# A change to a kernel

A Trainium2 kernel in raw Bass. Each change is traced through the code before it is run; then its result is given, and at the end why.

## The inputs

From the reference program:

~~~python
kernel_name = 'mk_adaln_attn_ffn_d1_seqx_r8_5a3939'
~~~

The reference program's inputs, by name, type and shape:

~~~text
x: float32 [32, 32, 512]
itok_B_0_30: int32 [32]
itok_B_0_7: int32 [32]
L0_cond_weights: float32 [32, 32, 32]
L0_attn_wq: float32 [512, 512]
L0_attn_wk: float32 [512, 512]
L0_attn_wv: float32 [512, 512]
L0_attn_wo: float32 [512, 512]
L0_cond2_W: float32 [512, 512]
L0_cond2_Wr: float32 [8, 512]
L0_cond2_A: float32 [8, 16, 512]
L0_cond2_B: float32 [8, 512, 16]
L0_ffn_up: float32 [16, 32, 128]
L0_ffn_down: float32 [16, 128, 32]
L0_ffn_perm: int32 [512]
~~~

## The kernel

This version passes the check below. Parts that the changes do not touch are left out, as marked.

~~~python
from contextlib import ExitStack
import numpy as np
import concourse.bass as bass
from concourse import mybir
F32 = mybir.dt.float32
F32R = mybir.dt.float32r
I32 = mybir.dt.int32
U32 = mybir.dt.uint32
BF16 = mybir.dt.bfloat16
ALU = mybir.AluOpType
ACT = mybir.ActivationFunctionType
AX_X = mybir.AxisListType.X
P = 128
B, T, D = 32, 32, 512
NH, HD = 32, 16
E, R = 8, 16
FH, FD, FM = 16, 32, 128
LANG_BIAS, SCALING = 5.0, 2.0
KC = D // P
TILES = B * T // P
BT = P // T
GT = 2
G = TILES // GT
N = GT * P
HC = P // HD
HG = HC // 2
XS = 2
MASKED = -1.0e30
NEVER = -3.0e38
_AT = {}
_W = 0
for _name, _n in [("ident", P), ("cos", T), ("sin", T), ("causal", T), ("head", HG), ("seq", BT),
                  ("pos", 1), ("expert", E), ("expert16", E)]:
    _AT[_name] = (_W, _W + _n)
    _W += _n
CW = _W
def constants():
    p = np.arange(P)
    c = np.zeros((P, CW), np.float32)
    def put(name, v):
        c[:, _AT[name][0]:_AT[name][1]] = v
# ... lines 42 to 46 left out
    put("cos", np.cos(by_row))
    put("sin", np.where((p % HD < HD // 2)[:, None], -np.sin(by_row), np.sin(by_row)))
    put("causal", np.where(np.arange(T)[None] <= (p % T)[:, None], 0.0, MASKED))
    put("head", (p // HD % HG)[:, None] == np.arange(HG)[None])
    put("seq", (p // T)[:, None] == np.arange(BT)[None])
    put("pos", (p % T)[:, None])
    put("expert", np.arange(E)[None])
    put("expert16", np.arange(E)[None] + 16)
    return c
def build(nc, x, xT, who, wcond, wq, wk, wv, wo, w2b, wr, wa, up, down, perm, consts, cols, rows, out):
    ctx = ExitStack()
    with ctx:
        def sb(name, shape, dt=F32):
            return ctx.enter_context(nc.sbuf_tensor(name, shape, dt))
        def sem(name):
            return ctx.enter_context(nc.semaphore(name))
        WT = {n: sb(f"{n}T", [P, 2, KC, D], F32R) for n in ("wq", "wk", "wv", "wo", "w2")}
# ... lines 64 to 70 left out
        xs = sb("xs", [P, XS, GT, D])
        wg = sb("wg", [P, TILES, T])
        wbd = sb("wbd", [P, GT, BT, T])
        xc = sb("xc", [P, 2, KC, N], F32R)
        qr = sb("qr", [P, KC, N])
        kr = sb("kr", [P, KC, N])
        rot = sb("rot", [P, 2, N])
        kbd = sb("kbd", [P, GT, KC, BT, HG * T])
        vz = sb("vz", [P, 3, NH // 2, 3 * HD])
        pr = sb("pr", [P, 5, NH // 2, T])
        pbd = sb("pbd", [P, 2, NH // 2, BT, T])
        x1 = sb("x1", [P, 2, KC, N], F32R)
        xt = sb("xt", [P, 2, KC, N])
# ... lines 84 to 92 left out
        def rows_of(tile):
            return tile.rearrange("p (c k) -> p c k", c=KC)
# ... lines 95 to 99 left out
        WB = D + P
# ... lines 101 to 108 left out
        def rot_of(g, i):
            return rot_odd if g == 0 and i % 2 else rot[:, :, :]
        def ropes_to(g, i):
            return 4 * g + i if g else min(i + 1, 3)
        kbd_pbd = [kbd[:, i, :, :, :].rearrange("p c b k -> p (c b k)").rearrange("p (h b t) -> p h b t", b=BT, t=T)
                   for i in range(2)]
        def pbd_of(g, t, i):
            return kbd_pbd[i] if (g, t) == (G - 1, 1) else pbd[:, i, :, :, :]
        def pT(i):
            return pr[:, (i - 1) % 5, :, :]
# ... lines 119 to 124 left out
        def cut(*shape):
            n = int(np.prod(shape))
            v = small[:, _s[0]:_s[0] + n]
            _s[0] += n
            return v if len(shape) == 1 else v.rearrange("p (a b) -> p a b", a=shape[0])
        mx, sm = cut(4, NH // 2), cut(4, NH // 2)
        langf = cut(TILES)
# ... lines 132 to 137 left out
        ids = sb("ids", [P, 3, TILES], I32)
        def con(name):
            return cst[:, _AT[name][0]:_AT[name][1]]
        ident = con("ident")
        BANKS = {"A": 2, "S": 2, "F": 4}
        rings = {r: [ctx.enter_context(nc.psum_tensor(f"ps_{r}{i}", [P, 512], F32)) for i in range(n)]
# ... lines 144 to 146 left out
        def A(g, k):
            return "A", 8 * g + k
        def S_at(g):
            return 8 * g - 2 if g else 0
        def S_scores(g, i):
            return "S", S_at(g) + i
        def PVi(g, t):
            return "S", S_at(g) + 4 + (2 if g else 1) * t
        def S_down(g, h):
            return "S", S_at(g + 1) + (5 + 2 * h if g + 1 < G else h)
        F_AT = {}
        def f_fill(*names):
            for name in names:
                F_AT[name] = len(F_AT)
        f_fill(("w2", 0), ("w2", 1), ("w2", 2), ("b", 0), ("w2", 3))
        def f_ffn(g):
            f_fill((g, "LR"), (g, "LH"), (g, "W", 0), (g, "LT"), (g, "W", 1), (g, "GTR"))
            f_fill(*((g, "UP", r, j) for r in range(2) for j in range(4)))
# ... lines 165 to 170 left out
        def Fi(*name):
            return "F", F_AT[name]
        def vz_of(g, t):
            return vz[:, (GT * g + t) % 3, :, :]
        def prep(name, k=0):
            return Fi(name, k)
        def wait_rope(eng, g, i):
            if (g, i) == (0, 3):
                eng.wait_ge(roped_v, 1)
            else:
                eng.wait_ge(roped, ropes_to(g, i))
        def wait_kbd(eng, g, t, c):
            s = (kbd_v, kbd_p)[c % 2] if g else (kbd_p, kbd_v)[c // 2]
            eng.wait_ge(s, 4 * g + 2 * t + (c // 2 if g else c % 2) + 1)
        COND, Q, K_, V = 0, 2, 4, 6
        def bank(item):
            r, n = item
            return rings[r][n % BANKS[r]]
        def wait_free(eng, item):
            r, n = item
            if n >= BANKS[r]:
                eng.wait_ge(free[r][n % BANKS[r]], n // BANKS[r])
        def wait_full(eng, item):
            r, n = item
            eng.wait_ge(full[r][n % BANKS[r]], n // BANKS[r] + 1)
        def wait_read(eng, item):
            r, n = item
            eng.wait_ge(free[r][n % BANKS[r]], n // BANKS[r] + 1)
        W_AT = {"wq": 0, "wk": 2, "wv": 4, "wo": 6, "a": 8, "r": 9}
        def wait_w(eng, name, n=2):
            if name == "wo":
                eng.wait_ge(wo_lo, n)
            else:
                eng.wait_ge(w_lo, W_AT[name] + n - (2 if name in ("a", "r") else 0))
        def wait_scored(eng, n):
            tile, c = n // KC, n % KC
            if c == KC - 1:
                wait_full(eng, S_scores(tile // GT, 2 * (tile % GT) + 1))
            else:
                eng.wait_ge(scored, (KC - 1) * tile + c + 1)
        def wait_pv(eng, n):
            tile, c = n // 4, n % 4
            if c == 3:
                wait_full(eng, PVi(tile // GT, tile % GT))
            else:
                eng.wait_ge(pv_done, 3 * tile + c + 1)
        def s_full(item):
            return full[item[0]][item[1] % BANKS[item[0]]]
        def s_free(item):
            return free[item[0]][item[1] % BANKS[item[0]]]
        d_x = [sem(f"d_x{g}") for g in range(G)]
        d_cst, d_ids, d_permc = sem("d_cst"), sem("d_ids"), sem("d_permc")
        d_w = {n: sem(f"d_{n}") for n in ("wq", "wk", "wv", "wo", "w2b", "a", "r")}
        d_seq, d_rows = sem("d_seq"), sem("d_rows")
        d_wq2 = sem("d_wq2")
        d_xt = [sem(f"d_xt{g}") for g in range(G)]
        d_x1 = [sem(f"d_x1_{g}") for g in range(G)]
        d_up, d_dn, d_wg, d_wgs = sem("d_up"), sem("d_dn"), sem("d_wg"), sem("d_wgs")
        w_hi, w_lo, wo_lo = sem("w_hi"), sem("w_lo"), sem("wo_lo")
        d_out = [sem(f"d_out{g}") for g in range(G)]
        idx_ready = sem("idx_ready")
        setup = sem("setup")
        wbd_ready = sem("wbd_ready")
        vz_zero = sem("vz_zero")
        prep_hi = sem("prep_hi")
        rows_ready = sem("rows_ready")
        d_cols, unperm_ready, y_hi = sem("d_cols"), sem("unperm_ready"), sem("y_hi")
        xc_hi = sem("xc_hi")
        rot_shuf, rot_sin, roped = sem("rot_shuf"), sem("rot_sin"), sem("roped")
        rot_v, roped_v = sem("rot_v"), sem("roped_v")
        kbd_v, kbd_p, scored = sem("kbd_v"), sem("kbd_p"), sem("scored")
        maxed, exped = sem("maxed"), sem("exped")
        mask_ready = sem("mask_ready")
        summed, recip, normed, turned = sem("summed"), sem("recip"), sem("normed"), sem("turned")
        pbd_zero, pbd_a, pv_done = sem("pbd_zero"), sem("pbd_a"), sem("pv_done")
        pbd_v, kbd_zero = sem("pbd_v"), sem("kbd_zero")
        o_hi = sem("o_hi")
        x1_hi, x1_low = sem("x1_hi"), sem("x1_low")
        gstep, gex_ready = sem("gstep"), sem("gex_ready")
        gap, gexp = sem("gap"), sem("gexp")
        hg_hi, hg_ready = sem("hg_hi"), sem("hg_ready")
        x_d = x.rearrange("(g t b) c d -> g (b c) t d", g=G, t=GT)
        out_d = out.rearrange("(g c p) n -> g p c n", g=G, p=P)
        w_d = {"wq": wq, "wk": wk, "wv": wv, "wo": wo}
        block = ctx.enter_context(nc.Block())
        @block.sync
        def _(sp):
            def load_x(g):
                sp.dma_start(xs[:, g % XS, :, :], x_d[g]).then_inc(d_x[g], 16)
            def load_xt(g):
                sp.dma_start(xt[:, g % 2, :, :], xT[g]).then_inc(d_xt[g], 16)
            def load_w(name):
                sp.dma_start(raw[name], w_d[name].rearrange("(c p) k -> p c k", p=P)).then_inc(d_w[name], 16)
            sp.dma_start(cst[:, :], consts).then_inc(d_cst, 16)
            wq_rows = wq.rearrange("(c p) k -> p c k", p=P)
            sp.dma_start(raw["wq"][:, 0:2, :], wq_rows[:, 0:2, :]).then_inc(d_w["wq"], 16)
            load_x(0)
            sp.dma_start(raw["wq"][:, 2:4, :], wq_rows[:, 2:4, :]).then_inc(d_wq2, 16)
            sp.wait_ge(d_wg, 16 * GT)
            load_w("wk")
            load_w("wv")
            sp.wait_ge(d_seq, 16)
            sp.dma_start(rows, seq_rows).then_inc(d_rows, 16)
            load_x(1)
            sp.wait_ge(d_rows, 16)
            sp.dma_start(wg[:, GT:TILES, :],
                         rows.rearrange("(t b) (c d) -> (b c) t d", b=BT, c=T)[:, GT:TILES, :]).then_inc(d_wgs, 16)
            wait_w(sp, "wk")
            load_w("wo")
            sp.dma_start(raw_a, wa.rearrange("(c p) k -> p c k", p=P)).then_inc(d_w["a"], 16)
            sp.dma_start(upw[:, :, :], up).then_inc(d_up, 16)
            sp.dma_start(dn[:, :, :], down).then_inc(d_dn, 16)
            wait_full(sp, A(0, COND + 1))
            load_x(2)
            load_xt(0)
            wait_w(sp, "wv")
            with nc.allow_non_contiguous_dma(reason="the router's eight columns, once"):
                sp.dma_start(raw_r, wr.rearrange("(c p) k -> p c k", p=P)).then_inc(d_w["r"], 16)
            wait_full(sp, prep("w2", KC - 1))
            load_xt(1)
            wait_full(sp, A(1, COND + 1))
            load_x(3)
            wait_full(sp, A(2, COND + 1))
            sp.dma_start(col_no, cols).then_inc(d_cols, 16)
            for g in range(G - 1):
                for i in range(2):
                    wait_read(sp, Fi(g, "WO", i))
                sp.dma_start(out_d[g], xt[:, g % 2, :, :]).then_inc(d_x1[g], 16)
                if g + 2 < G:
                    sp.wait_ge(d_x1[g], 16)
                    sp.wait_ge(x1_low, 2 * g + 2)
                    load_xt(g + 2)
            for i in range(2):
                at = slice(2 * i, 2 * i + 2)
                wait_read(sp, Fi(G - 1, "UN", i))
                sp.dma_start(out_d[G - 1][:, at, :], xt[:, (G - 1) % 2, at, :]).then_inc(d_out[G - 1], 16)
            for g in range(G):
                sp.wait_ge(d_out[g], 16 * KC if g < G - 1 else 16 * 2)
        @block.gpsimd
        def _(pool):
            pool.memset(vz[:, :, :, :], 0.0).then_inc(vz_zero, 1)
            def cond_rows(t):
                pool.indirect_dma_start(out=wg[:, t, :], out_offset=None,
                                        in_=wcond.rearrange("s c d -> (s c) d"),
                                        in_offset=bass.IndirectOffsetOnAxis(ap=idx[:, t:t + 1], axis=0)
                                        ).then_inc(d_wg, 16)
            def cond_seqs():
                pool.indirect_dma_start(out=seq_rows, out_offset=None,
                                        in_=wcond.rearrange("s c d -> s (c d)"),
                                        in_offset=bass.IndirectOffsetOnAxis(
                                            ap=ids[0:B, 2, 0:1].bitcast(U32), axis=0)
                                        ).then_inc(d_seq, 16)
            def perm_rows():
                for c in range(KC):
                    pool.indirect_dma_start(out=raw_w2b[c], out_offset=None, in_=w2b,
                                            in_offset=bass.IndirectOffsetOnAxis(
                                                ap=permc[:, c:c + 1].bitcast(U32), axis=0)
                                            ).then_inc(d_w["w2b"], 16)
            def rope(g, i):
                dst = (qr, kr)[i // 2][:, 2 * (i % 2):2 * (i % 2) + 2, :].rearrange("p c (b d) -> p (c b) d", d=T)
                rv = rot_of(g, i).rearrange("p c (b d) -> p (c b) d", d=T)
                pool.wait_ge(rot_shuf, ropes_to(g, i))
                pool.tensor_tensor(rv, rv, con("sin").unsqueeze(1).to_broadcast([P, 2 * N // T, T]),
                                   ALU.mult).then_inc(rot_sin, 1)
                pool.wait_ge(rot_sin, ropes_to(g, i))
                wait_read(pool, A(g, (Q, K_)[i // 2] + i % 2))
                pool.tensor_tensor(dst, dst, rv, ALU.add).then_inc(roped, 1)
            def k_blocks(g, t, c):
                n = 8 * g + 4 * t + c
                wait_rope(pool, g, 2 + c // 2)
                if g == 0 and t == 1:
                    wait_full(pool, prep("w2", KC - 1))
                if g:
                    wait_scored(pool, n - GT * KC)
                kv = kr[:, c, P * t:P * t + P].rearrange("p (b s) -> p b s", b=BT)
                pool.tensor_tensor(
                    kbd[:, t, c, :, :].rearrange("p b (h s) -> p b h s", h=HG),
                    kv.unsqueeze(2).to_broadcast([P, BT, HG, T]),
                    con("head").unsqueeze(1).unsqueeze(3).to_broadcast([P, BT, HG, T]),
                    ALU.mult).then_inc(kbd_p, 1)
            def kbd_zeros(t):
                wait_full(pool, S_scores(G - 1, 2 * t + 1))
                pool.memset(kbd[:, t, :, :, :], 0.0).then_inc(kbd_zero, 1)
            def wo_los():
                for h in range(2):
                    rows = slice(2 * h, 2 * h + 2)
                    pool.wait_ge(w_hi, W_AT["wo"] + h + 1)
                    pool.tensor_tensor(WT["wo"][:, 1, rows, :], raw["wo"][:, rows, :],
                                       WT["wo"][:, 0, rows, :].bitcast(F32), ALU.subtract).then_inc(wo_lo, 1)
            def add_rows(g):
                pool.wait_ge(rows_ready, G - 1)
                pool.wait_ge(d_x1[g], 16)
                for c in range(KC):
                    wait_read(pool, S_down(g, c // 2))
                    pool.indirect_dma_start(out=out, out_offset=bass.IndirectOffsetOnAxis(
                                                ap=row_at[:, g, c:c + 1], axis=0),
                                            in_=y[:, c, :], in_offset=None, compute_op=ALU.add
                                            ).then_inc(d_out[g], 16)
            def norm(g, i):
                n = 4 * g + i
                pool.wait_ge(recip, n + 1)
                pool.tensor_tensor(pr[:, i, :, :], pr[:, i, :, :],
                                   mx[:, i, :].unsqueeze(2).to_broadcast([P, NH // 2, T]),
                                   ALU.mult).then_inc(normed, 1)
            pool.wait_ge(idx_ready, 1)
            cond_rows(0)
            cond_rows(1)
            pool.wait_ge(d_ids, 16)
            cond_seqs()
            pool.memset(pbd[:, 1, :, :, :], 0.0).then_inc(pbd_zero, 1)
            pool.wait_ge(d_permc, 16)
            pool.wait_ge(d_w["wk"], 16)
            perm_rows()
            for i in range(3):
                rope(0, i)
            for t in range(GT):
                for c in range(2):
                    k_blocks(0, t, c)
            wait_w(pool, "wq")
            pool.memset(pbd[:, 0, :, :, :], 0.0).then_inc(pbd_zero, 1)
            for g in range(G):
                if g == G - 1:
                    kbd_zeros(0)
                norm(g, 0)
                norm(g, 1)
                if g == G - 1:
                    kbd_zeros(1)
                if g == 0:
                    wo_los()
                if g + 1 < G:
                    rope(g + 1, 0)
                norm(g, 2)
                norm(g, 3)
                if g + 1 < G:
                    for i in range(1, 4):
                        rope(g + 1, i)
                    for t in range(GT):
                        k_blocks(g + 1, t, 1)
                        k_blocks(g + 1, t, 3)
                if g:
                    add_rows(g - 1)
        @block.tensor
        def _(pe):
            def mm3(dst, hi_l, lo_l, hi_r, lo_r, start, stop, skip=False):
                pe.matmul(dst, hi_l, hi_r, start=start, stop=False, skip_group_check=skip)
                pe.matmul(dst, hi_l, lo_r, start=False, stop=False, skip_group_check=skip)
                return pe.matmul(dst, lo_l, hi_r, start=False, stop=stop, skip_group_check=skip)
            def prep_w2(k):
                it = prep("w2", k)
                wait_free(pe, it)
                for c in range(KC):
                    last = pe.transpose(bank(it)[:, P * c:P * c + P], raw_w2b[c][:, P * k:P * k + P], ident)
                last.then_inc(s_full(it), 1)
            def prep_b():
                it = prep("b")
                wait_free(pe, it)
                for c in range(KC):
                    last = pe.transpose(bank(it)[:, P * c:P * c + P], raw_w2b[c][:, D:WB], ident)
                last.then_inc(s_full(it), 1)
            def cond(g, t):
                pe.wait_ge(d_x[g], 16)
                pe.wait_ge(wbd_ready, g + 1)
                it = A(g, COND + t)
                wait_free(pe, it)
                for c in range(KC):
                    last = pe.matmul(bank(it)[:, P * c:P * c + P], xs[:, g % XS, t, P * c:P * c + P],
                                     wbd[:, t, :, :], start=True, stop=True)
                last.then_inc(s_full(it), 1)
            def qk(g, name, first, i):
                W = WT[name]
                if name == "wq" and i == 0:
                    for t in range(GT):
                        wait_read(pe, A(g, COND + t))
                it = A(g, first + i)
                wait_free(pe, it)
                for h in range(2):
                    c = 2 * i + h
                    for k in range(KC):
                        if g == 0 and c == 0 and k % 2 == 0:
                            wait_w(pe, name, k // 2 + 1)
                        last = mm3(bank(it)[:, N * h:N * h + N],
                                   W[:, 0, k, P * c:P * c + P], W[:, 1, k, P * c:P * c + P],
                                   xc[:, 0, k, :], xc[:, 1, k, :], k == 0, k == KC - 1)
                last.then_inc(s_full(it), 1)
            def v(g, t):
                it = A(g, V + t)
                wait_free(pe, it)
                W = WT["wv"]
                for k in range(KC):
                    last = mm3(bank(it)[:, :], xc[:, 0, k, P * t:P * t + P], xc[:, 1, k, P * t:P * t + P],
                               W[:, 0, k, :], W[:, 1, k, :], k == 0, k == KC - 1)
                last.then_inc(s_full(it), 1)
            def scores(g, t):
                its = [S_scores(g, 2 * t + r) for r in range(2)]
                if g == 0 and t == 0:
                    pe.wait_ge(mask_ready, 2)
                for it in its:
                    wait_free(pe, it)
                    pe.matmul(bank(it)[:, :], ident_b[:, :], mask_b[:, :].unsqueeze(1).to_broadcast([P, NH // 2, T]),
                              start=True, stop=False, skip_group_check=True)
                wait_rope(pe, g, 3)
                for c in range(KC):
                    wait_kbd(pe, g, t, c)
                    for b in range(BT):
                        at = P * t + T * b
                        for r in range(2):
                            rows = slice(P // 2 * r, P // 2 * r + P // 2)
                            last = pe.matmul(bank(its[r])[T * b:T * b + T, P * c:P * c + P],
                                             qr[rows, c, at:at + T], kbd[rows, t, c, b, :], start=False, stop=True,
                                             skip_group_check=True)
                            if c == KC - 1 and b == BT - 1:
                                last.then_inc(s_full(its[r]), 1)
                    if c < KC - 1:
                        last.then_inc(scored, 1)
            def pv(g, t, c):
# ... lines 486 to 493 left out
                for e in range(2):
                    for j in range(4):
                        last = pe.matmul(bank(it)[32 * j:32 * j + 32, P * c:P * c + P],
                                         vz_of(g, t)[:, 4 * c + j, HD * e:HD * e + 2 * HD],
                                         pbd_of(g, t, c // 2)[:, HC * (c % 2) + 2 * j + e, :, :],
                                         start=(e == 0), stop=(e == 1), skip_group_check=True)
                last.then_inc(pv_done if c < KC - 1 else s_full(it), 1)
            def wo_proj(g, i):
                it = Fi(g, "WO", i)
# ... lines 503 to 513 left out
            def lora_down(g):
                lr, lh = Fi(g, "LR"), Fi(g, "LH")
                wait_free(pe, lr)
                wait_free(pe, lh)
                for i in range(2):
                    pe.wait_ge(x1_low, 2 * g + i + 1)
                    for it, m, w in ((lr, E, rT), (lh, P, aT)):
                        for k in (2 * i, 2 * i + 1):
                            last = mm3(bank(it)[0:m, 0:N], w[:, 0, k, :], w[:, 1, k, :],
                                       x1[:, 0, k, :], x1[:, 1, k, :], k == 0, k == KC - 1)
                        if i == 1:
                            last.then_inc(s_full(it), 1)
            def turn_logits(g):
                it = Fi(g, "LT")
                wait_free(pe, it)
                wait_read(pe, Fi(g, "LR"))
                for t in range(GT):
                    last = pe.transpose(bank(it)[:, E * t:E * t + E], lg[:, P * t:P * t + P], ident[0:E, 0:E])
                last.then_inc(s_full(it), 1)
            def turn_gates(g):
                it = Fi(g, "GTR")
                wait_free(pe, it)
                pe.wait_ge(gex_ready, g + 1)
                for t in range(GT):
                    last = pe.transpose(bank(it)[:, P * t:P * t + P],
                                        gex[:, t, :, :].rearrange("p e r -> p (e r)"), ident)
                last.then_inc(s_full(it), 1)
            def experts_base(g, c):
                it = Fi(g, "W", c // 2)
                if c % 2 == 0:
                    wait_free(pe, it)
                W, h = WT["w2"], c % 2
                for k in range(KC):
                    mm3(bank(it)[:, N * h:N * h + N], W[:, 0, k, P * c:P * c + P], W[:, 1, k, P * c:P * c + P],
                        x1[:, 0, k, :], x1[:, 1, k, :], h == 0 and k == 0, False, skip=True)
            def experts_lora(g, i):
                it = Fi(g, "W", i)
                pe.wait_ge(hg_ready, g + 1)
                for h in range(2):
                    c = 2 * i + h
                    last = mm3(bank(it)[:, N * h:N * h + N], bT[:, 0, P * c:P * c + P], bT[:, 1, P * c:P * c + P],
                               hg[:, 0, :], hg[:, 1, :], False, h == 1, skip=True)
                last.then_inc(s_full(it), 1)
            def ffn_up(g, r):
                wait_read(pe, Fi(g, "W", r))
                for c in (2 * r, 2 * r + 1):
                    for j in range(4):
                        it = Fi(g, "UP", r, j)
                        if c % 2 == 0:
                            wait_free(pe, it)
                        at = slice(FD * j, FD * j + FD)
                        last = pe.matmul(bank(it)[:, N * (c % 2):N * (c % 2) + N], upw[at, c, :], x2[at, c, :],
                                         start=True, stop=True)
                        if c % 2:
                            last.then_inc(s_full(it), 1)
            def ffn_down(g, c):
                it = S_down(g, c // 2)
                if c % 2 == 0:
                    wait_free(pe, it)
                    for j in range(4):
                        wait_read(pe, Fi(g, "UP", c // 2, j))
                for j in range(4):
                    last = pe.matmul(bank(it)[32 * j:32 * j + 32, N * (c % 2):N * (c % 2) + N],
                                     dn[:, 4 * c + j, :], act[:, c // 2, j, c % 2, :],
                                     start=True, stop=True)
                if c % 2:
                    last.then_inc(s_full(it), 1)
# ... lines 581 to 612 left out
            for g in range(G):
# ... lines 614 to 627 left out
                if more:
                    qk(g + 1, "wq", Q, 1)
                else:
                    for c in range(KC):
                        pv(g, 0, c)
# ... lines 633 to 649 left out
                elif more:
# ... lines 651 to 667 left out
                    pv(g, 1, 3)
                else:
                    ffn_up(g - 1, 0)
                    ffn_up(g - 1, 1)
# ... lines 672 to 684 left out
                if g == 0:
                    wait_read(pe, prep("w2", KC - 1))
                    wait_read(pe, prep("b"))
                    wait_w(pe, "r", 1)
                    pe.wait_ge(d_up, 16)
                    pe.wait_ge(d_dn, 16)
            lora_down(G - 1)
            experts_base(G - 1, 0)
# ... lines 693 to 709 left out
        def _(sc):
            def copy(dst, src):
                return sc.activation(dst, src, ACT.Copy)
            def w_his(name, src, dst, landed):
                for h, got in enumerate(landed):
                    if got is not None:
                        sc.wait_ge(got, 16)
                    rows = slice(KC // len(landed) * h, KC // len(landed) * h + KC // len(landed))
                    copy(dst[:, 0, rows, :], src[:, rows, :]).then_inc(w_hi, 1)
            def blocks(g):
                sc.wait_ge(d_wgs, 16)
                wait_full(sc, A(g - 1, COND + 1))
                for b in range(BT):
                    i = sc.activation(wbd[:, :, b, :], wg[:, GT * g:GT * g + GT, :], ACT.Copy,
                                      scale=con("seq")[:, b:b + 1])
                i.then_inc(wbd_ready, 1)
            def turned_hi(it, dst):
                wait_full(sc, it)
                copy(dst, bank(it)[:, :]).then_inc(prep_hi, 1)
            def cond_hi(g, t):
                it = A(g, COND + t)
                wait_full(sc, it)
                copy(xc[:, 0, :, P * t:P * t + P], bank(it)[:, :].rearrange("p (c n) -> p c n", c=KC)
                     ).then_inc(xc_hi, 1)
            def v_out(g, t):
                it = A(g, V + t)
                if g == 0 and t == 0:
                    sc.wait_ge(vz_zero, 1)
                if GT * g + t >= 3:
                    wait_full(sc, PVi(*divmod(GT * g + t - 3, GT)))
                wait_full(sc, it)
                dst = vz_of(g, t).rearrange("p q (s f) -> p q s f", f=HD)[:, :, 0:3:2, :]
                copy(dst, bank(it)[:, :].rearrange("p (q s f) -> p q s f", s=2, f=HD)).then_inc(s_free(it), 1)
            def exp(g, i):
                wait_read(sc, S_scores(g, i))
                sc.activation(pr[:, i, :, :], pr[:, i, :, :], ACT.Exp, scale=float(HD) ** -0.5
                              ).then_inc(exped, 1)
            def gate_exp(g):
                sc.wait_ge(gap, g + 1)
                sc.activation(e2, e2, ACT.Exp).then_inc(gexp, 1)
            def gelu_table(g):
                sc.activation(unused[:, g:g + 1], con("pos"), ACT.Gelu)
            def h_out(g):
                it = Fi(g, "LH")
                wait_full(sc, it)
                copy(hs, bank(it)[:, 0:N]).then_inc(s_free(it), 1)
            def probs_block(g, t, i):
# ... lines 757 to 760 left out
                elif n >= 2:
                    wait_pv(sc, 2 * (n - 2) + 1)
                else:
                    sc.wait_ge(pbd_zero, 2)
                for b in range(BT if g < G - 1 else 2):
                    at = slice(T * b, T * b + T)
                    last = copy(pbd_of(g, t, i)[at, :, b, :], pT(2 * t + i)[at, :, :])
                last.then_inc(pbd_a, 1)
            def split_hi(it, dst, s):
                wait_full(sc, it)
                copy(dst, bank(it)[:, :].rearrange("p (c n) -> p c n", n=dst.shape[-1])).then_inc(s, 1)
            def gelu(g, r):
                for j in range(4):
                    it = Fi(g, "UP", r, j)
                    wait_full(sc, it)
                    if g and j == 0:
                        wait_full(sc, S_down(g - 1, r))
                    sc.activation(act[:, r, j, :, :], bank(it)[:, :].rearrange("p (h n) -> p h n", h=2), ACT.Gelu
                                  ).then_inc(s_free(it), 1)
            def x2_out(g):
                for i in range(2):
                    it = Fi(g, "W", i)
                    wait_full(sc, it)
                    copy(x2[:, 2 * i:2 * i + 2, :], bank(it)[:, :].rearrange("p (c n) -> p c n", n=N)
                         ).then_inc(s_free(it), 1)
            def y_out(g, i):
                it = S_down(g, i)
                wait_full(sc, it)
                if g:
                    sc.wait_ge(d_out[g - 1], 16 * KC)
                copy(y[:, 2 * i:2 * i + 2, :], bank(it)[:, :].rearrange("p (c n) -> p c n", n=N)
                     ).then_inc(s_free(it), 1)
            def y_his(i):
                wait_full(sc, Fi(G - 1, "WO", 1))
                split_hi(S_down(G - 1, i), y2[:, 0, 2 * i:2 * i + 2, :], y_hi)
            def o_out(g, t):
                if g + 1 < G:
                    wait_full(sc, A(g + 1, V + t))
                split_hi(PVi(g, t), attn[:, 0, :, P * t:P * t + P], o_hi)
            def x1_out(g, i):
                wait_read(sc, Fi(g, "WO", i))
                copy(x1[:, 0, 2 * i:2 * i + 2, :], xt[:, g % 2, 2 * i:2 * i + 2, :]).then_inc(x1_hi, 1)
# ... lines 803 to 806 left out
            cond_hi(0, 1)
            w_his("wk", raw["wk"], WT["wk"], (d_w["wk"], None))
            w_his("wv", raw["wv"], WT["wv"], (d_w["wv"], None))
            blocks(1)
            for k in range(KC - 1):
                turned_hi(prep("w2", k), WT["w2"][:, 0, k, :])
            turned_hi(prep("b"), bT[:, 0, :])
            w_his("wo", raw["wo"], WT["wo"], (d_w["wo"], None))
            v_out(0, 0)
            turned_hi(prep("w2", KC - 1), WT["w2"][:, 0, KC - 1, :])
# ... lines 817 to 823 left out
            for g in range(G):
# ... lines 825 to 840 left out
                if not more:
# ... lines 842 to 847 left out
                    y_out(g - 1, 1)
                else:
                    if g:
                        probs_block(g, 0, 0)
                        gelu(g - 1, 0)
                        probs_block(g, 0, 1)
                        gelu(g - 1, 1)
                    probs_block(g, 1, 0)
                    v_out(g + 1, 0)
                    o_out(g, 0)
                    if g:
                        y_out(g - 1, 0)
                    probs_block(g, 1, 1)
                    v_out(g + 1, 1)
                    if g:
                        y_out(g - 1, 1)
                    o_out(g, 1)
                x1_out(g, 0)
                if g + 2 < G:
                    wait_full(sc, Fi(g, "WO", 1))
                    cond_hi(g + 2, 0)
                x1_out(g, 1)
                if g + 2 < G:
                    cond_hi(g + 2, 1)
            h_out(G - 1)
            gate_exp(G - 1)
            gelu_table(G - 1)
            x2_out(G - 1)
            gelu(G - 1, 0)
            gelu(G - 1, 1)
            y_his(0)
            y_his(1)
        @block.vector
        def _(ve):
            steps = [0]
            def step(ins):
                steps[0] += 1
                ins.then_inc(setup, 1)
                ve.wait_ge(setup, steps[0])
            def split_lo(it, hi, lo, s_hi, n_hi):
                ve.wait_ge(s_hi, n_hi)
                src = bank(it)[:, 0:hi.free_size()]
                if len(hi.shape) == 3:
                    src = src.rearrange("p (c n) -> p c n", n=hi.shape[-1])
                wait_full(ve, it)
                ve.tensor_tensor(lo, src, hi.bitcast(F32), ALU.subtract).then_inc(s_free(it), 1)
            def w_los(name, src, dst, n, halves=(0, 1)):
                for h in halves[:n]:
                    rows = slice(KC // n * h, KC // n * h + KC // n)
                    ve.wait_ge(w_hi, W_AT[name] + h + 1)
                    ve.tensor_tensor(dst[:, 1, rows, :], src[:, rows, :], dst[:, 0, rows, :].bitcast(F32),
                                     ALU.subtract).then_inc(w_lo, 1)
            def w2_los(*ks):
                for k in ks:
                    split_lo(prep("w2", k), WT["w2"][:, 0, k, :], WT["w2"][:, 1, k, :], prep_hi,
                             k + 1 if k < KC - 1 else KC + 1)
            def cond_lo(g, t):
                at = slice(P * t, P * t + P)
                split_lo(A(g, COND + t), xc[:, 0, :, at], xc[:, 1, :, at], xc_hi, GT * g + t + 1)
            def blocks(g):
                ve.wait_ge(*((d_wgs, 16) if g else (d_wg, 16 * GT)))
                if g:
                    wait_full(ve, A(g - 1, COND + 1))
                for b in range(BT):
                    i = ve.tensor_scalar(wbd[:, :, b, :], wg[:, GT * g:GT * g + GT, :],
                                         con("seq")[:, b:b + 1], None, ALU.mult)
                i.then_inc(wbd_ready, 1)
            def rope(g, i):
                n = 4 * g + i
                it = A(g, (Q, K_)[i // 2] + i % 2)
                dst = (qr, kr)[i // 2][:, 2 * (i % 2):2 * (i % 2) + 2, :].rearrange("p c (b d) -> p (c b) d", d=T)
                src = bank(it)[:, :]
                wait_full(ve, it)
                if n > 1:
                    ve.wait_ge(roped, n - 1)
                if (g, i) == (0, 2):
                    ve.wait_ge(d_rows, 16)
                half = HD // 2
                order = [(j + half) if j % HD < half else (j - half) for j in range(32)]
                ve.stream_shuffle(rot_of(g, i).rearrange("p c n -> p (c n)"), src, order
                                  ).then_inc(rot_v if (g, i) == (0, 3) else rot_shuf, 1)
                ve.tensor_tensor(dst, src.rearrange("p (c d) -> p c d", d=T),
                                 con("cos").unsqueeze(1).to_broadcast([P, 2 * N // T, T]), ALU.mult
                                 ).then_inc(s_free(it), 1)
                if (g, i) == (0, 3):
                    rv = rot_of(g, i).rearrange("p c (b d) -> p (c b) d", d=T)
                    ve.wait_ge(rot_v, 1)
                    ve.tensor_tensor(rv, rv, con("sin").unsqueeze(1).to_broadcast([P, 2 * N // T, T]),
                                     ALU.mult).then_inc(rot_v, 1)
                    ve.wait_ge(rot_v, 2)
                    wait_read(ve, it)
                    ve.tensor_tensor(dst, dst, rv, ALU.add).then_inc(roped_v, 1)
            def k_blocks(g, t, c):
                n = 8 * g + 4 * t + c
                wait_rope(ve, g, 2 + c // 2)
                if g == 0 and t == 1:
                    wait_full(ve, prep("w2", KC - 1))
                if g:
                    wait_scored(ve, n - GT * KC)
                kv = kr[:, c, P * t:P * t + P].rearrange("p (b s) -> p b s", b=BT)
                ve.tensor_tensor(
                    kbd[:, t, c, :, :].rearrange("p b (h s) -> p b h s", h=HG),
                    kv.unsqueeze(2).to_broadcast([P, BT, HG, T]),
                    con("head").unsqueeze(1).unsqueeze(3).to_broadcast([P, BT, HG, T]),
                    ALU.mult).then_inc(kbd_v, 1)
            def max_shift(g, i):
                it = S_scores(g, i)
                n = 4 * g + i
                src = bank(it)[:, :].rearrange("p (h s) -> p h s", s=T)
                wait_full(ve, it)
                ve.tensor_reduce(mx[:, i, :], src, AX_X, ALU.max).then_inc(maxed, 1)
                ve.wait_ge(maxed, n + 1)
                ve.tensor_tensor(pr[:, i, :, :], src, mx[:, i, :].unsqueeze(2).to_broadcast([P, NH // 2, T]),
                                 ALU.subtract).then_inc(s_free(it), 1)
            def sums(g, i):
                n = 4 * g + i
                ve.wait_ge(exped, n + 1)
                ve.tensor_reduce(sm[:, i, :], pr[:, i, :, :], AX_X, ALU.add).then_inc(summed, 1)
                ve.wait_ge(summed, n + 1)
                ve.reciprocal(mx[:, i, :], sm[:, i, :]).then_inc(recip, 1)
            def turn(g, i):
                ve.wait_ge(normed, 4 * g + i + 1)
                if i:
                    ve.wait_ge(turned, 4 * g + i)
                ve.transpose(pT(i), pr[:, i, :, :]).then_inc(turned, 1)
            def probs_half(t, i):
                ve.wait_ge(turned, 4 * (G - 1) + 2 * t + i + 1)
                if t:
                    ve.wait_ge(kbd_zero, i + 1)
                else:
                    wait_pv(ve, 8 * (G - 1) + 2 * i - 3)
                for b in range(2, BT):
                    at = slice(T * b, T * b + T)
                    last = ve.tensor_copy(pbd_of(G - 1, t, i)[at, :, b, :], pT(2 * t + i)[at, :, :])
                last.then_inc(pbd_v, 1)
            def o_lo(g, t):
                at = slice(P * t, P * t + P)
                o = attn
                split_lo(PVi(g, t), o[:, 0, :, at], o[:, 1, :, at], o_hi, GT * g + t + 1)
            def add_x(g, i):
                it = Fi(g, "WO", i)
                half = xt[:, g % 2, 2 * i:2 * i + 2, :]
                wait_full(ve, it)
                ve.wait_ge(d_xt[g], 16)
                ve.tensor_tensor(half, bank(it)[:, :].rearrange("p (c n) -> p c n", n=N), half, ALU.add
                                 ).then_inc(s_free(it), 1)
            def x1_lo(g, i):
                at = slice(2 * i, 2 * i + 2)
                ve.wait_ge(x1_hi, 2 * g + i + 1)
                ve.tensor_tensor(x1[:, 1, at, :], xt[:, g % 2, at, :], x1[:, 0, at, :].bitcast(F32), ALU.subtract
                                 ).then_inc(x1_low, 1)
            def unpermuter():
                wait_full(ve, A(G - 1, Q + 1))
                ve.wait_ge(d_cols, 16)
                for c in range(KC):
                    ve.tensor_scalar(unperm[:, c, :], col_no, permf[:, c:c + 1], None, ALU.is_equal
                                     ).then_inc(unperm_ready, 1)
            def y_lo(i):
                split_lo(S_down(G - 1, i), y2[:, 0, 2 * i:2 * i + 2, :], y2[:, 1, 2 * i:2 * i + 2, :], y_hi, i + 1)
            def add_ffn(i):
                it = Fi(G - 1, "UN", i)
                half = xt[:, (G - 1) % 2, 2 * i:2 * i + 2, :]
                wait_full(ve, it)
                ve.tensor_tensor(half, bank(it)[:, :].rearrange("p (c n) -> p c n", n=N), half, ALU.add
                                 ).then_inc(s_free(it), 1)
            def logits_out(g):
                it = Fi(g, "LR")
                wait_full(ve, it)
                ve.tensor_copy(lg, bank(it)[0:E, 0:N]).then_inc(s_free(it), 1)
            gsteps = [0]
            def gate(ins):
                gsteps[0] += 1
                ins.then_inc(gstep, 1)
                ve.wait_ge(gstep, gsteps[0])
            def gates_top(g):
                it = Fi(g, "LT")
                wide = [P, GT, E]
                def w(v):
                    return v.unsqueeze(2).to_broadcast(wide)
                experts_, experts16 = (con(n).unsqueeze(1).to_broadcast(wide) for n in ("expert", "expert16"))
                wait_full(ve, it)
                ve.tensor_tensor(L, bank(it)[:, 0:GT * E].rearrange("p (t e) -> p t e", t=GT),
                                 bias[:, GT * g:GT * g + GT, :], ALU.add).then_inc(s_free(it), 1)
                wait_read(ve, it)
                for src, m, oh in ((L, m1, oh1), (L2, m2, oh2)):
                    gate(ve.tensor_reduce(m, src, AX_X, ALU.max))
                    gate(ve.tensor_tensor(eq, src, w(m), ALU.is_equal))
                    gate(ve.scalar_tensor_tensor(out=cand, in0=eq, scalar=-16.0, in1=experts16,
                                                 op0=ALU.mult, op1=ALU.add))
                    gate(ve.tensor_reduce(i1, cand, AX_X, ALU.min))
                    gate(ve.tensor_tensor(oh, experts_, w(i1), ALU.is_equal))
                    if oh is oh1:
                        gate(ve.scalar_tensor_tensor(out=L2, in0=oh1, scalar=NEVER, in1=L,
                                                     op0=ALU.mult, op1=ALU.add))
                ve.tensor_tensor(e2, m2, m1, ALU.subtract).then_inc(gap, 1)
            def gates_out(g):
                def w(v):
                    return v.unsqueeze(2).to_broadcast([P, GT, E])
                ve.wait_ge(gexp, g + 1)
                gate(ve.tensor_scalar(g2, e2, 1.0, None, ALU.add))
                gate(ve.reciprocal(g1, g2))
                gate(ve.tensor_tensor(g2, e2, g1, ALU.mult))
                gate(ve.tensor_tensor(oh1, oh1, w(g1), ALU.mult))
                gate(ve.tensor_tensor(oh2, oh2, w(g2), ALU.mult))
                gate(ve.tensor_tensor(cand, oh1, oh2, ALU.add))
                ve.tensor_scalar(gex, cand.unsqueeze(3).to_broadcast([P, GT, E, R]), SCALING, None,
                                 ALU.mult).then_inc(gex_ready, 1)
            def gate_h(g):
                it = Fi(g, "GTR")
                wait_full(ve, it)
                wait_read(ve, Fi(g, "LH"))
                ve.tensor_tensor(hgf, bank(it)[:, 0:N], hs, ALU.mult).then_inc(s_free(it), 1)
                wait_read(ve, it)
                ve.tensor_copy(hg[:, 0, :], hgf).then_inc(hg_hi, 1)
                ve.wait_ge(hg_hi, g + 1)
                ve.tensor_tensor(hg[:, 1, :], hgf, hg[:, 0, :].bitcast(F32), ALU.subtract).then_inc(hg_ready, 1)
            ve.wait_ge(d_ids, 16)
            ve.wait_ge(d_cst, 16)
            ve.tensor_scalar(idx[:, :], ids[:, 0, :], float(T), con("pos"), ALU.mult, ALU.add).then_inc(idx_ready, 1)
            step(ve.tensor_copy(langf, ids[:, 1, :]))
            step(ve.tensor_tensor(bias, con("expert").unsqueeze(1).to_broadcast([P, TILES, E]),
                                  langf.unsqueeze(2).to_broadcast([P, TILES, E]), ALU.is_equal))
            step(ve.tensor_scalar(bias, bias, LANG_BIAS, None, ALU.mult))
            ve.tensor_copy(mask_b[:, :], con("causal")).then_inc(mask_ready, 1)
            ve.tensor_copy(ident_b[:, :], ident).then_inc(mask_ready, 1)
            ve.wait_ge(d_permc, 16)
            step(ve.tensor_copy(permf, permc[:, :]))
            for g in range(G - 1):
                ve.tensor_scalar(row_at[:, g, :], permc[:, :], 1.0, float(D * g), ALU.mult, ALU.add
                                 ).then_inc(rows_ready, 1)
            w_los("wq", raw["wq"], WT["wq"], 2, (0,))
            blocks(0)
            w_los("wq", raw["wq"], WT["wq"], 2, (1,))
            cond_lo(0, 0)
            cond_lo(0, 1)
            w_los("wk", raw["wk"], WT["wk"], 2)
            rope(0, 0)
            rope(0, 1)
            w_los("wv", raw["wv"], WT["wv"], 2, (0,))
            rope(0, 2)
            w_los("wv", raw["wv"], WT["wv"], 2, (1,))
            rope(0, 3)
            k_blocks(0, 0, 2)
            k_blocks(0, 0, 3)
            w2_los(0)
            max_shift(0, 0)
            max_shift(0, 1)
            k_blocks(0, 1, 2)
            k_blocks(0, 1, 3)
            sums(0, 0)
            sums(0, 1)
            w2_los(1)
            cond_lo(1, 0)
            turn(0, 0)
            cond_lo(1, 1)
            turn(0, 1)
            for g in range(G):
                more = g + 1 < G
                if g and not more:
                    max_shift(g, 0)
                    max_shift(g, 1)
                    logits_out(g - 1)
                    sums(g, 0)
                    sums(g, 1)
                    gates_top(g - 1)
                    turn(g, 0)
                    turn(g, 1)
                    max_shift(g, 2)
                    gates_out(g - 1)
                    probs_half(0, 0)
                    probs_half(0, 1)
                    max_shift(g, 3)
                    gate_h(g - 1)
                    sums(g, 2)
                    sums(g, 3)
                    o_lo(g, 0)
                elif g:
                    max_shift(g, 0)
                    max_shift(g, 1)
                    logits_out(g - 1)
                    gates_top(g - 1)
                    max_shift(g, 2)
                    gates_out(g - 1)
                    max_shift(g, 3)
                    sums(g, 0)
# ... lines 1133 to 1139 left out
                    rope(g + 1, 1)
                else:
                    w2_los(2)
                    max_shift(0, 2)
# ... lines 1144 to 1152 left out
                if g == 0:
                    rope(1, 2)
                    blocks(2)
                    rope(1, 3)
                    o_lo(0, 0)
# ... lines 1158 to 1164 left out
                elif more:
                    if g + 2 < G:
                        blocks(g + 2)
                    rope(g + 1, 2)
                    rope(g + 1, 3)
# ... lines 1170 to 1174 left out
                    o_lo(g, 1)
                else:
                    probs_half(1, 0)
                    probs_half(1, 1)
# ... lines 1179 to 1196 left out
_INS = ["x", "xT", "ids", "L0_cond_weights", "L0_attn_wq", "L0_attn_wk", "L0_attn_wv", "L0_attn_wo", "w2b",
        "L0_cond2_Wr", "L0_cond2_A", "L0_ffn_up", "L0_ffn_down", "L0_ffn_perm"]
def laid_out(inputs):
    a = {n: np.asarray(inputs[n]) for n in inputs}
    a["xT"] = a["x"].reshape(G, N, KC, P).transpose(0, 3, 2, 1)
    heads = np.array([(16 * r + 4 * c + h) * HD + d for c in range(KC) for r in range(2) for h in range(HG)
                      for d in range(HD)])
    seq_at = (BT * np.arange(TILES)[None] + (np.arange(P) // T)[:, None])
    of_seq = np.broadcast_to(a["itok_B_0_30"][np.arange(P) % B][:, None], (P, TILES))
    a["ids"] = np.stack([a["itok_B_0_30"][seq_at], a["itok_B_0_7"][seq_at], of_seq], axis=1)
    for n in ("L0_attn_wq", "L0_attn_wk"):
# ... lines 1208 to 1216 left out
def kernel(**inputs):
# ... lines 1218 to 1222 left out
    def give(name, a):
        a = np.ascontiguousarray(a)
        arrays[name] = a
        args.append(nc.dram_tensor(name, a.shape, mybir.dt.from_np(a.dtype), kind="ExternalInput").ap())
# ... lines 1227 to 1231 left out
    args.append(nc.dram_tensor("rows", (B, T * T), F32, kind="Internal").ap())
    args.append(nc.dram_tensor("out_0", (G * D, N), F32, kind="ExternalOutput").ap())
# ... lines 1234 to 1237 left out
~~~

## The check

Each version is built for the chip and then run in the instruction-level simulator with its race detector on. The run must end, and the outputs must be finite and agree with the reference within bounds. A version can fail by a data race, a semaphore race, a deadlock, NaN or inf, wrong values, a read of memory that it has not written, or a refusal by the build. The simulator fills memory that was never written with NaN and refuses most reads of bytes that still belong to an earlier tile.

## Change 1, to the kernel above

~~~diff
--- before.py
+++ after.py
@@ -429,7 +429,7 @@
                 last.then_inc(s_full(it), 1)
             def cond(g, t):
                 pe.wait_ge(d_x[g], 16)
-                pe.wait_ge(wbd_ready, g + 1)
+                pe.wait_ge(wbd_ready, g + 2 if g else t + 1)
                 it = A(g, COND + t)
                 wait_free(pe, it)
                 for c in range(KC):
@@ -904,10 +904,14 @@
             def cond_lo(g, t):
                 at = slice(P * t, P * t + P)
                 split_lo(A(g, COND + t), xc[:, 0, :, at], xc[:, 1, :, at], xc_hi, GT * g + t + 1)
+            def first_blocks(t):
+                ve.wait_ge(d_wg, 16 * (t + 1))
+                for b in range(BT):
+                    i = ve.tensor_scalar(wbd[:, t, b, :], wg[:, t, :], con("seq")[:, b:b + 1], None, ALU.mult)
+                i.then_inc(wbd_ready, 1)
             def blocks(g):
-                ve.wait_ge(*((d_wgs, 16) if g else (d_wg, 16 * GT)))
-                if g:
-                    wait_full(ve, A(g - 1, COND + 1))
+                ve.wait_ge(d_wgs, 16)
+                wait_full(ve, A(g - 1, COND + 1))
                 for b in range(BT):
                     i = ve.tensor_scalar(wbd[:, :, b, :], wg[:, GT * g:GT * g + GT, :],
                                          con("seq")[:, b:b + 1], None, ALU.mult)
@@ -1076,7 +1080,8 @@
                 ve.tensor_scalar(row_at[:, g, :], permc[:, :], 1.0, float(D * g), ALU.mult, ALU.add
                                  ).then_inc(rows_ready, 1)
             w_los("wq", raw["wq"], WT["wq"], 2, (0,))
-            blocks(0)
+            first_blocks(0)
+            first_blocks(1)
             w_los("wq", raw["wq"], WT["wq"], 2, (1,))
             cond_lo(0, 0)
             cond_lo(0, 1)
~~~

### Trace

1. The hunks, in order.
 - Hunk 1, `cond` on the tensor engine: the wait on `wbd_ready` goes from `g + 1` to `g + 2 if g else t + 1`. It touches semaphore `wbd_ready`, buffer `wbd`, banks A0 and A1.
 - Hunk 2, vector: a new `first_blocks(t)` waits `d_wg >= 16 * (t + 1)`, writes `wbd[:, t, b, :]` from `wg[:, t, :]` and increments `wbd_ready`. `blocks(g)` loses its g = 0 branch and always waits `d_wgs` and the A bank.
 - Hunk 3, vector: `blocks(0)` becomes `first_blocks(0)` and `first_blocks(1)`, before the second half of wq's low part.

2. Sizes. B*T = 1024, so TILES = 8, GT = 2, G = 4, BT = 4, T = 32. `wg` is [128, 8, 32] and `wbd` is [128, 2, 4, 32], both fp32 in SBUF.

3. Does the count of `wbd_ready` match? The increments are: `first_blocks(0)` gives 1, `first_blocks(1)` gives 2, the scalar engine's `blocks(1)` gives 3, the vector's `blocks(2)` (under `if g == 0`) gives 4, and `blocks(g + 2)` at g = 1 gives 5. At g = 2, `if g + 2 < G` is false. The waits are: cond(0, 0) at 1, cond(0, 1) at 2, g = 1 at 3, g = 2 at 4, g = 3 at 5. They line up, first, middle and last.

4. Could the scalar engine's increment for g = 1 arrive ahead of the vector's second, so that 2 is met by the wrong one? The scalar `blocks(1)` begins with `wait_full(sc, A(g - 1, COND + 1))`, that is A(0, 1), which is filled by cond(0, 1), which waits for 2. So the third increment comes after both vector ones. For the vector's `blocks(2)`, `wait_full(ve, A(g - 1, COND + 1))` is A(1, 1) = item 9, filled by cond(1, 1) after 3. The chain is closed on every trip. Between the two vector increments, they are on one engine whose queue is strict FIFO, and the count 1 can only be the first block's.

5. Does cond(0, 0) now overlap with writes to what it reads? It reads `wbd[:, 0, :, :]`, while `first_blocks(1)` writes `wbd[:, 1, b, :]`. These are bytes 0..511 and 512..1023 of each partition's row. Disjoint. The increment sits on the last of four `tensor_scalar` writes only, as in `blocks`; the vector queue is FIFO, so the last one's completion is taken as covering the first three. A0 and A1 are not touched by the vector engine before they are full.

6. Operands. `wbd[:, t, b, :]` and `wg[:, t, :]` are both [128, 32] in SBUF, and `con("seq")[:, b:b + 1]` is a [128, 1] scalar; `cst` is covered by the earlier `ve.wait_ge(d_cst, 16)`. The only tensor input is `wg`, and all start at partition 0. Nothing here is illegal, and no space is added.

7. Which waits went with the removed branch? Only `(d_wg, 16 * GT)` = 32 for g = 0. It is replaced by 16 for t = 0 and 32 for t = 1. The value 32 still means that both gathers are complete. What does 16 mean?

8. The increments of `d_wg`. On gpsimd, `cond_rows(0)` and `cond_rows(1)` stand next to each other after `pool.wait_ge(idx_ready, 1)`; each is an `indirect_dma_start` into `wg[:, t, :]` with `.then_inc(d_wg, 16)`. Between them there is no wait, so both gathers are in flight at once on one semaphore.

9. Can 16 be reached without gather 0 having landed? The Trainium skill's page on DMA says that a software-generated DMA's 16 comes as one increment from each of the 16 engines, each landing after that engine's own data, and that with two DMAs in flight on one semaphore a wait for the first's total can be satisfied by early completions of the second; it asks for one semaphore per slot in flight. By hand: engines 0 to 14 finish gather 0 and gather 1's share on engine 0 finishes, giving 15 + 1 = 16, while engine 15 still has rows of `wg[:, 0, :]` to write. `ve.wait_ge(d_wg, 16)` passes.

10. Does something else close that? The issuing order on the Pool queue does not: nothing orders DMAs across the 16 engines. The vector engine's earlier waits are `d_ids`, `d_cst`, `d_permc` and `w_hi` for wq; none depends on gather 0. `wq` arrives by its own sync-queue loads and `permc` by another DMA. The sync engine's `sp.wait_ge(d_wg, 16 * GT)` comes before `load_w("wk")`, but `first_blocks(0)` needs only the first half of wq. No line orders gather 0's last row before the read of `wg[:, 0, :]`.

11. How does the rest of the code treat the same situation? The second half of wq has its own `d_wq2` instead of a second 16 on `d_w["wq"]`; `d_x`, `d_xt`, `d_x1` and `d_out` are one per group, and `d_out` is waited for at its full `16 * KC`. The previous wait of 32 on `d_wg` was such a full total. The new 16 is the only printed partial wait on a semaphore with two DMAs outstanding.

12. Remaining places. `blocks` for g of 2 and 3 reads `wg[:, 4:8, :]`, covered by `d_wgs` at 16, a single DMA. No printed caller uses `blocks(0)` on the vector engine. The cond calls in the tensor engine's start lie in left-out lines; their order does not change the finding. For deadlock: both counts of `d_wg` do arrive, since `idx_ready` precedes this code on the vector engine.

13. Weighing. The counts of `wbd_ready`, the disjoint halves of `wbd` and the operands all hold. One fault stands: `ve.wait_ge(d_wg, 16)` can be met by increments of either gather. It is a matter of which increments meet the wait, so a race detector should meet it as a semaphore race at that wait; the unordered read of `wg[:, 0, :]` is its consequence and would be the data-race name for the same spot. Forecast: it fails with a semaphore race on `d_wg`. The doubt left is whether the detector treats the two gathers from one queue as completing in order.

Verdict before the run: it fails with a semaphore race (chance of passing: 10 in 100).

### Result

The version failed with a semaphore race.

~~~text
SemaphoreRace: DVE (I-2838) waits for semaphore $143 d_wg >= 16, which can be met by Pool (I-109) (incremented it to 16) and also by Pool (I-112) (incremented it to 32): on hardware the wait may pass after either.
~~~

## Trying a fix

Steps 8 to 10 found this fault. The message's Pool instructions I-109 and I-112, reaching 16 and 32, are cond_rows(0) and cond_rows(1); DVE I-2838 is first_blocks(0)'s wait for 16. A repair must give each gather its own semaphore, with sync still waiting for both.

~~~diff
--- before.py
+++ after.py
@@ -226,5 +226,6 @@
         d_xt = [sem(f"d_xt{g}") for g in range(G)]
         d_x1 = [sem(f"d_x1_{g}") for g in range(G)]
-        d_up, d_dn, d_wg, d_wgs = sem("d_up"), sem("d_dn"), sem("d_wg"), sem("d_wgs")
+        d_up, d_dn, d_wgs = sem("d_up"), sem("d_dn"), sem("d_wgs")
+        d_wg = [sem(f"d_wg{t}") for t in range(GT)]
         w_hi, w_lo, wo_lo = sem("w_hi"), sem("w_lo"), sem("wo_lo")
         d_out = [sem(f"d_out{g}") for g in range(G)]
@@ -267,5 +268,6 @@
             load_x(0)
             sp.dma_start(raw["wq"][:, 2:4, :], wq_rows[:, 2:4, :]).then_inc(d_wq2, 16)
-            sp.wait_ge(d_wg, 16 * GT)
+            for t in range(GT):
+                sp.wait_ge(d_wg[t], 16)
             load_w("wk")
             load_w("wv")
@@ -314,5 +316,5 @@
                                         in_=wcond.rearrange("s c d -> (s c) d"),
                                         in_offset=bass.IndirectOffsetOnAxis(ap=idx[:, t:t + 1], axis=0)
-                                        ).then_inc(d_wg, 16)
+                                        ).then_inc(d_wg[t], 16)
             def cond_seqs():
                 pool.indirect_dma_start(out=seq_rows, out_offset=None,
@@ -906,5 +908,5 @@
                 split_lo(A(g, COND + t), xc[:, 0, :, at], xc[:, 1, :, at], xc_hi, GT * g + t + 1)
             def first_blocks(t):
-                ve.wait_ge(d_wg, 16 * (t + 1))
+                ve.wait_ge(d_wg[t], 16)
                 for b in range(BT):
                     i = ve.tensor_scalar(wbd[:, t, b, :], wg[:, t, :], con("seq")[:, b:b + 1], None, ALU.mult)
~~~

Each semaphore now has one DMA, so 16 means that this gather has landed whole, and every printed use of d_wg is converted. Sync still waits for both gathers before load_w("wk"). The patch adds one semaphore. The remaining risks are a use of d_wg in a left-out line, which would no longer build, and a second race in the split of wbd_ready; its increments are ordered by the vector queue and by A(0, 1), so a pass is likely. Chance of passing: 91 in 100.

The patched version passed the check.

The run confirms that one semaphore per gather removes the race and that no second fault appears in this check; the patched version was not run on a chip. The patch cures the fault, and the change's split of the first blocks stays. It gives up no overlap: each wait covers its own gather, and sync waits for both as before. The cost is one more semaphore. The "must" before the patch is too strong: a wait for 32 in `first_blocks(0)`, or a Pool wait for gather 0 before `cond_rows(1)` is issued, would also remove the race, but the first undoes the split of the waits and the second keeps the two gathers from being in flight together. The printed lines show no other place to mend.

## Why change 1 failed

The rule is from the Trainium skill's page on DMA: a software-generated DMA's 16 is one increment per engine, the engines finish independently, and a wait for the first DMA's total can pass on early completions of the second. Before the change, the printed waits on `d_wg` were for the full total of both gathers.

The result on a chip could be wrong: `first_blocks(0)` could read stale rows of `wg[:, 0, :]`; that page records stale partitions from this pattern on trn2.

The trace in hindsight. The forecast was right. Steps 8 and 9 decided it, and both hold. Step 11's `16 * KC` for `d_out` is right only for the groups before the last; the last group's two DMAs are waited for at `16 * 2`, also in full. Step 10's list of the vector engine's earlier waits leaves out those on `setup` inside `step`; these are met by the vector engine's own instructions and do not depend on gather 0, so its conclusion stands. Step 4 says that the scalar `blocks(1)` begins with `wait_full`, but `sc.wait_ge(d_wgs, 16)` comes first; the order that the step needs is still there. The counts 1 to 5 of `wbd_ready` in step 3 recompute, and the patched version, which keeps them, passed. The failing run settles the doubt in step 13: the checker does not treat two gathers of one queue as completing in order. The tensor engine's start in step 12 rested on left-out lines.

To carry over. When a change splits one wait for the full total of several DMAs into waits for partial totals, check whether those DMAs can be in flight together on that semaphore; if so, a partial count does not say which of them has landed.
